# A change to a kernel

A Trainium2 kernel in raw Bass. Each change is traced through the code before it is run; then its result is given, and at the end why.

## The inputs

From the reference program:

~~~python
kernel_name = 'mk_perceiver_d2_seqx_r4_59ca26'
~~~

The reference program's inputs, by name, type and shape:

~~~text
x: float32 [4, 256, 256]
ctx_1024: float32 [4, 4096, 256]
mask_BxSxS2_ik1: int32 [4, 256, 4096]
L0_xattn_Wq: float32 [1024, 256]
L0_xattn_bq: float32 [1024]
L0_xattn_Wk: float32 [1024, 256]
L0_xattn_bk: float32 [1024]
L0_xattn_Wv: float32 [1024, 256]
L0_xattn_bv: float32 [1024]
L0_xattn_Wo: float32 [256, 1024]
L0_xattn_bo: float32 [256]
L0_attn_in_w: float32 [1024, 256]
L0_attn_conv_w: float32 [512, 1, 4]
L0_attn_conv_b: float32 [512]
L0_attn_xproj_w: float32 [48, 512]
L0_attn_dt_w: float32 [512, 16]
L0_attn_dt_b: float32 [512]
L0_attn_A_log: float32 [512, 16]
L0_attn_D: float32 [512]
L0_attn_out_w: float32 [256, 512]
L0_ffn_norm_gamma: float32 [256]
L0_ffn_slot_norm_gamma: float32 [256]
L0_ffn_slot_embeds: float32 [8, 128, 256]
L0_ffn_w1: float32 [8, 256, 1024]
L0_ffn_b1: float32 [8, 1024]
L0_ffn_w2: float32 [8, 1024, 256]
L0_ffn_b2: float32 [8, 256]
L1_xattn_Wq: float32 [256, 256]
L1_xattn_bq: float32 [256]
L1_xattn_Wk: float32 [256, 256]
L1_xattn_bk: float32 [256]
L1_xattn_Wv: float32 [256, 256]
L1_xattn_bv: float32 [256]
L1_xattn_Wo: float32 [256, 256]
L1_xattn_bo: float32 [256]
L1_attn_Wq: float32 [256, 256]
L1_attn_bq: float32 [256]
L1_attn_Wk: float32 [256, 256]
L1_attn_bk: float32 [256]
L1_attn_Wv: float32 [256, 256]
L1_attn_bv: float32 [256]
L1_attn_Wo: float32 [256, 256]
L1_attn_bo: float32 [256]
L1_ffn_w_gate: float32 [768, 256]
L1_ffn_w_up: float32 [768, 256]
L1_ffn_w_down: float32 [256, 768]
~~~

## The kernel

This version passes the check below. Parts that the changes do not touch are left out, as marked.

~~~python
from contextlib import ExitStack
import concourse.bass as bass
from concourse import mybir
F32 = mybir.dt.float32
F32R = mybir.dt.float32r
BF16 = mybir.dt.bfloat16
I32 = mybir.dt.int32
ALU = mybir.AluOpType
ACT = mybir.ActivationFunctionType
AX = mybir.AxisListType
RED = bass.bass_isa.ReduceOp
P = 128
BANK = 512
B = 4
S = 256
D = 256
S2 = 4096
KD = D // P
QT = S // P
NT = B * QT
TOK = B * S
LN_EPS = 1e-5
XN_DH = 16
XN_HEADS = 4
XN_GROUPS = D // XN_DH // XN_HEADS
class Stage:
    def __init__(self, k, name):
        self.sem = k.ctx.enter_context(k.nc.semaphore(name))
        self.count = 0
    def by(self, instruction, step=1):
        instruction.then_inc(self.sem, step)
        self.count += step
        return (self, self.count)
class Kernel:
    def __init__(self, nc, ctx, dram, out):
        self.nc, self.ctx, self.dram, self.out = nc, ctx, dram, out
        self.seen = {}
        self.pe, self.act, self.dve, self.pool, self.sp = nc.tensor, nc.scalar, nc.vector, nc.gpsimd, nc.sync
        self.stages = {}
    def sb(self, name, shape, dt=F32, *, scope=None):
        return (scope or self.ctx).enter_context(self.nc.sbuf_tensor(name, shape, dt))
    def stage(self, name):
        if name not in self.stages:
            self.stages[name] = Stage(self, name)
        return self.stages[name]
    def load(self, name, dst, src, queue=None, after=()):
        queue = queue or self.sp
        self.wait(queue, *after)
        return self.stage(name).by(queue.dma_start(dst, src), 16)
    def wait(self, engine, *marks):
        for mark in marks:
            if mark is None:
                continue
            stage, value = mark
            if self.seen.get((id(engine), stage), 0) < value:
                engine.wait_ge(stage.sem, value)
                self.seen[(id(engine), stage)] = value
def setup(k):
    k.X = k.sb("x_residual", [P, NT, D])
    k.PS = k.ctx.enter_context(k.nc.psum_tensor("psum", [P, 8, BANK], F32))
    k.bank_free = [None] * 8
    k.ident = k.sb("identity", [P, P])
# ... lines 63 to 70 left out
    cleared = consts.by(k.pool.memset(k.eps[:], LN_EPS))
    k.wait(k.pool, cleared)
    k.consts_ready = consts.by(k.pool.affine_select(
        out=k.ident[:], in_=k.ident[:], compare_op=ALU.not_equal, fill=1.0, base=0, pattern=[[-1, P]],
# ... lines 75 to 108 left out
def layer_norm(k, banks):
    ln = k.stage("ln_dve")
    for t in range(NT):
        k.wait(k.dve, k.x_ready[t])
        stats = ln.by(k.dve.bn_stats(k.stats[:, t, :], k.X[:, t, :]))
    k.wait(k.dve, stats)
    for t in range(NT):
        var = ln.by(k.dve.bn_aggr(k.mv[:, t, :], k.stats[:, t, :]))
    k.wait(k.act, var)
    root = k.stage("ln_act").by(k.act.activation(k.std[:], k.mv[:, :, 1], ACT.Sqrt, bias=k.eps[:, 0:1]))
    k.wait(k.dve, root)
    rstd = ln.by(k.dve.reciprocal(k.rstd[:], k.std[:]))
    k.wait(k.dve, rstd, var)
    k.y_ready = [ln.by(k.dve.tensor_scalar(k.Y[:, t, :], k.X[:, t, :], k.mv[:, t, 0:1], k.rstd[:, t:t + 1],
                                           ALU.subtract, ALU.mult)) for t in range(NT)]
    k.yt_ready = transposed(k, "yt", k.Y, k.y_ready, k.YT, banks)
def cross_attention_wide(k):
    DH, MASKED = 1024, -2.0 ** 15
    HK, CH = DH // P, S2 // BANK
    JC = BANK // P
    PIECES = 4
    scale = DH ** -0.5
    d = k.dram
    with ExitStack() as scope:
        def sb(name, shape, dt=F32):
            return k.sb("xw_" + name, shape, dt, scope=scope)
# ... lines 135 to 139 left out
        E = sb("scores", [P, 2, S2])
        wq, wk, wv, wo = (E[:, n // 2, n % 2 * HK * D:(n % 2 + 1) * HK * D].rearrange("p (k d) -> p k d", k=HK)
                          for n in range(4))
        ET = sb("weights_transposed", [P, 2, JC, P])
        A, M = sb("a", [P, KD, D]), sb("m", [P, KD, D])
        cq, u = sb("cq", [P, KD]), sb("u", [P, KD])
        small = sb("small", [P, 2, NT])
# ... lines 147 to 154 left out
        for name, tile in (("L0_xattn_Wq", wq), ("L0_xattn_Wk", wk)):
            w_in.append(k.load("xw_" + name, tile, d[name].rearrange("(k p) d -> p k d", p=P)))
        for name, tile in (("L0_xattn_bq", bq), ("L0_xattn_bk", bk), ("L0_xattn_bv", bv)):
            w_in.append(k.load("xw_" + name, tile[:], d[name], k.act))
        bo_in = k.load("xw_bo", bo[:], d["L0_xattn_bo"].rearrange("(a d) -> a d", a=1).partition_broadcast(P), k.act)
        ct_in, cn_in, mask_in = {}, {}, {}
        def load_ctxT(b, c, after=()):
            ct_in[b, c] = k.load(f"xw_ctxT{c}", ctxT[:, c, :, :],
                                 d["ctxT"][b].rearrange("(k p) s -> p k s", p=P)[:, :, c * BANK:(c + 1) * BANK],
                                 after=after)
        def load_ctxN(b, c, after=()):
            cn_in[b, c] = k.load(f"xw_ctxN{c}", ctxN[:, c, :, :],
                                 d["ctx_1024"][b, c * BANK:(c + 1) * BANK, :].rearrange("(j p) d -> p j d", p=P),
                                 after=after)
        def load_mask(i, after=()):
            mask_in[i] = k.load(f"xw_mask{i % 2}", mask[:, i % 2, :],
                                d["mask_BxSxS2_ik1"][i // QT, (i % QT) * P:(i % QT + 1) * P, :], after=after)
# ... lines 172 to 185 left out
        def folded(bank, left, right, out, after):
            k.wait(k.pe, k.bank_free[bank], *after)
            for c in range(KD):
                for h in range(HK):
                    last = k.pe.matmul(k.PS[:, bank, c * D:(c + 1) * D], left[:, h, c * P:(c + 1) * P], right[:, h, :],
                                       start=(h == 0), stop=(h == HK - 1))
            there = pe.by(last)
            k.wait(k.dve, there)
            k.bank_free[bank] = prep.by(k.dve.tensor_copy(out[:], k.PS[:, bank, :].rearrange("p (c n) -> p c n", c=KD)))
            return k.bank_free[bank]
# ... lines 196 to 208 left out
        n = 0
        for half in range(TOK // BANK):
            for c in range(KD):
                bank = 6 + n % 2
# ... lines 213 to 226 left out
        k.wait(k.dve, pe.by(last), vec_done)
        c_done = k.bank_free[5] = prep.by(k.dve.tensor_scalar(small[:, 0, :], k.PS[:, 5, 0:NT], beta[:, 0:1], -scale,
                                                              ALU.add, ALU.mult))
        k.wait(k.dve, c_done)
        fill_done = prep.by(k.dve.tensor_scalar(fill[:], small[:, 0, :], MASKED, None, ALU.add))
        M_done = folded(4, wv, wo, M, (wv_in, wo_in))
        k.wait(k.pe, k.bank_free[5], wide)
        for h in range(HK):
            last = k.pe.matmul(k.PS[:, 5, 0:D], bvB[:, h, :], wo[:, h, :], start=(h == 0), stop=(h == HK - 1))
        k.wait(k.dve, pe.by(last), bo_in)
        row = k.bank_free[5] = prep.by(k.dve.tensor_tensor(rowC[:], k.PS[:, 5, 0:D], bo[:], ALU.add))
        k.wait(k.pool, row, k.y_ready[NT - 1])
        plus = k.stage("xw_plus_pool")
        x_plus = [plus.by(k.pool.tensor_tensor(k.X[:, t, :], k.X[:, t, :], rowC[:], ALU.add)) for t in range(NT)]
        s_pe, s_dve, s_act = k.stage("xw_scores_pe"), k.stage("xw_scores_dve"), k.stage("xw_fill_act")
        t_pe, e_act = k.stage("xw_transposed_pe"), k.stage("xw_exp_act")
        t_act, t_dve = k.stage("xw_et_act"), k.stage("xw_et_dve")
        z_pe, z_act, z_dve = k.stage("xw_z_pe"), k.stage("xw_z_act"), k.stage("xw_z_dve")
        E_free, exp_done, scores_read = [A_done, row], {}, {}
        peaks_done, peak_done, exp_piece = {}, {}, {}
        S_BANKS, T_BANKS, Z_BANK, ZT_BANK, O_BANK = (0, 1, 2), (3, 4), 5, 6, 7
        ET_free = [None, None]
        count = {"s": 0, "t": 0}
        def scores(i):
            b = i // QT
            k.wait(k.act, E_free[i % 2], fill_done)
            filled = s_act.by(k.act.activation(E[:, i % 2, :], k.zero[:, 0:1].to_broadcast([P, S2]), ACT.Identity,
                                               bias=fill[:, i:i + 1]))
            for c in range(CH):
# ... lines 256 to 261 left out
                there = s_pe.by(last)
                if i % QT == QT - 1 and b + 1 < B:
                    load_ctxT(b + 1, c, after=(there,))
                k.wait(k.dve, there, filled, mask_in[i])
# ... lines 266 to 272 left out
        def exponentials(i, piece):
            if piece == 0:
                k.wait(k.dve, peaks_done[i])
                peak_done[i] = s_dve.by(k.dve.tensor_reduce(neg[:, i:i + 1], peaks[:, i % 2, :], AX.X, ALU.max,
                                                            negate=True))
            k.wait(k.act, peak_done[i], scores_read.get(i - 2))
            part = E[:, i % 2, piece * S2 // PIECES:(piece + 1) * S2 // PIECES]
            exp_done[i] = exp_piece[i, piece] = e_act.by(k.act.activation(
                part, part, ACT.Exp, bias=neg[:, i:i + 1], accum_out=sums[:, i % 2, piece:piece + 1]))
        def reciprocal_sum(i):
            k.wait(k.dve, exp_done[i])
            k.wait(k.dve, s_dve.by(k.dve.tensor_reduce(total[:, i:i + 1], sums[:, i % 2, :], AX.X, ALU.add)))
            scores_read[i] = s_dve.by(k.dve.reciprocal(rinv[:, i:i + 1], total[:, i:i + 1]))
        def weighted(i):
            b = i // QT
            et_ready = {}
            def turn(c):
                bank, slot = T_BANKS[c % 2], c % 2
                k.wait(k.pe, k.bank_free[bank], exp_piece[i, c * PIECES // CH])
                for j in range(JC):
                    at = c * BANK + j * P
                    last = k.pe.transpose(k.PS[:, bank, j * P:(j + 1) * P], E[:, i % 2, at:at + P], k.ident[:])
                there = t_pe.by(last)
                if c == CH - 1:
# ... lines 297 to 303 left out
            for c in range(CH):
# ... lines 305 to 307 left out
                for j in range(JC):
                    last = k.pe.matmul(k.PS[:, Z_BANK, 0:D], ET[:, c % 2, j, :], ctxN[:, c, j, :],
                                       start=(c + j == 0), stop=(c == CH - 1 and j == JC - 1))
                there = ET_free[c % 2] = z_pe.by(last)
                if i % QT == QT - 1 and b + 1 < B:
                    load_ctxN(b + 1, c, after=(there,))
                if i + 1 < NT and c >= CH - 2 - PIECES and c < CH - 2:
                    exponentials(i + 1, c - (CH - 2 - PIECES))
                if c == 1:
# ... lines 317 to 320 left out
            for c in range(KD):
                last = k.pe.transpose(k.PS[:, ZT_BANK, c * P:(c + 1) * P], z[:, c * P:(c + 1) * P], k.ident[:])
            z_free[0] = z_pe.by(last)
            k.wait(k.dve, z_free[0], zt_free[0])
# ... lines 325 to 331 left out
            k.x_ready[i] = k.bank_free[O_BANK] = z_dve.by(
                k.dve.tensor_tensor(k.X[:, i, :], k.X[:, i, :], k.PS[:, O_BANK, 0:D], ALU.add))
        z_free, zt_free = [None], [None]
        for i in range(NT):
# ... lines 336 to 343 left out
def mixer(k):
    DI, N, RANK, TAPS = 512, 16, 16, 4
    DT, PAD = DI // P, TAPS - 1
    HALF = 2 * S
    NQ = 2
    NU = N // NQ
    DECAYS, STATES = 3, 5
    AHEAD, BEHIND = 2, 2
    d = k.dram
    with ExitStack() as scope:
        def sb(name, shape, dt=F32):
            return k.sb("mx_" + name, shape, dt, scope=scope)
        out_w = sb("out_w", [P, DT, D])
        conv_w, conv_b = sb("conv_w", [P, DT, TAPS]), sb("conv_b", [P, DT])
        dt_w, dt_b = sb("dt_w", [P, DI]), sb("dt_b", [P, DT])
        A, skip = sb("a", [P, DT, N]), sb("skip", [P, DT])
        Bb, Cb = sb("b_all_channels", [P, N, HALF]), sb("c_all_channels", [P, N, HALF])
        in_w = Bb[:].rearrange("p n t -> p (n t)")[:, 0:2 * KD * DI].rearrange("p (k n) -> p k n", k=KD)
        xproj = Bb[:, N - 1, :].rearrange("p (k n) -> p k n", k=DT)
        xpad = Cb[:].rearrange("p n t -> p (n t)")[:, 0:2 * B * (PAD + S)].rearrange("p (a b s) -> p a b s", a=2, b=B)
        U = sb("u", [P, DT, TOK])
        gate = [k.Y[:].rearrange("p t d -> p (t d)")[:, i * TOK:(i + 1) * TOK] for i in range(2)]
        gate += [k.YT[:, 0, :], k.YT[:, 1, :]]
        delta = sb("delta", [P, DT, TOK])
        du = sb("du", [P, 2, HALF])
        xdbl = sb("dt_b_c", [P, TOK])
        decay, state = sb("decay", [P, DECAYS, NQ, HALF]), sb("state", [P, STATES, NQ, HALF])
        clear = k.stage("mx_clear")
        clear.by(k.pool.memset(xproj, 0.0))
        clear.by(k.pool.memset(dt_w[:], 0.0))
        cleared = clear.by(k.pool.memset(xpad[:, :, :, 0:PAD], 0.0))
        in_ready = k.load("mx_in_w", in_w, d["L0_attn_in_wT"].rearrange("(k p) n -> p k n", p=P))
        small = []
        for name, tile in (("conv_w", conv_w), ("conv_b", conv_b), ("dt_b", dt_b), ("D", skip), ("A_log", A)):
            small.append(k.load("mx_" + name, tile[:], d["L0_attn_" + name], k.act))
        small.append(k.load("mx_xproj", xproj[:, :, 0:RANK + 2 * N], d["L0_attn_xproj_wT"].rearrange(
            "(k p) n -> p k n", p=P), after=(cleared,)))
        small.append(k.load("mx_dt_w", dt_w[0:RANK, :], d["L0_attn_dt_wT"]))
        out_ready = k.load("mx_out_w", out_w[:], d["L0_attn_out_wT"].rearrange("(k p) n -> p k n", p=P))
        layer_norm(k, [0, 1, 2, 3])
        pe, act, dve, pool = (k.stage("mx_" + n) for n in ("pe", "act", "dve", "pool"))
        turn = [0]
        def bank():
            turn[0] += 1
            return (0, 1, 4, 5)[turn[0] % 4]
        context = context_projection(k, sb, (2, 3, 6, 7))
        def fill_in(pieces):
            for _ in range(pieces):
                next(context, None)
        xpad_free = [None, None]
        u_ready, gate_ready = [], []
        yt = [m for half in k.yt_ready for m in half]
        for m in range(2 * DT):
            slot = m % 2
            copied, held = [], []
            for half in range(2):
                b = bank()
                held.append(b)
                k.wait(k.pe, in_ready, k.bank_free[b], *yt)
                for kd in range(KD):
# ... lines 404 to 406 left out
                if m < DT:
                    k.wait(k.act, there, cleared, xpad_free[slot])
                    k.bank_free[b] = act.by(k.act.copy(xpad[:, slot, 2 * half:2 * half + 2, PAD:],
                                                       k.PS[:, b, :].rearrange("p (b s) -> p b s", b=2)))
                    copied.append(k.bank_free[b])
            if m == 2 * DT - 2:
                late = held
# ... lines 414 to 419 left out
            for mm, half, b in gates:
                k.wait(k.act, there)
                k.bank_free[b] = act.by(k.act.activation(gate[mm - DT][:, half * BANK:(half + 1) * BANK],
                                                         k.PS[:, b, :], ACT.Silu))
                gate_ready.append(k.bank_free[b])
            if m < DT:
                u = U[:, m, :].rearrange("p (b s) -> p b s", b=B)
                k.wait(k.dve, *copied, *small)
                tap = dve.by(k.dve.tensor_scalar(u, xpad[:, slot, :, 0:S], conv_w[:, m, 0:1], conv_b[:, m:m + 1],
                                                 ALU.mult, ALU.add))
                for j in range(1, TAPS):
                    k.wait(k.dve, tap)
                    tap = dve.by(k.dve.scalar_tensor_tensor(u, xpad[:, slot, :, j:j + S], conv_w[:, m, j:j + 1], u,
                                                            ALU.mult, ALU.add))
                xpad_free[slot] = tap
                k.wait(k.act, tap)
                u_ready.append(act.by(k.act.activation(U[:, m, :], U[:, m, :], ACT.Silu)))
                fill_in(2)
        fill_in(4)
        for half in range(2):
            b = bank()
            k.wait(k.pe, k.bank_free[b], *u_ready, *small)
            for m in range(DT):
                last = k.pe.matmul(k.PS[:, b, :], xproj[:, m, :], U[:, m, half * BANK:(half + 1) * BANK],
                                   start=(m == 0), stop=(m == DT - 1))
            k.wait(k.dve, pe.by(last))
            xdbl_ready = k.bank_free[b] = dve.by(k.dve.tensor_copy(xdbl[:, half * BANK:(half + 1) * BANK],
                                                                   k.PS[:, b, :]))
        k.wait(k.act, *small)
        k.wait(k.dve, act.by(k.act.activation(A[:], A[:], ACT.Exp)))
        A_ready = dve.by(k.dve.tensor_scalar(A[:], A[:], -1.0, None, ALU.mult))
        delta_ready = []
        for m in range(DT):
            lo = 4 * (m % 2)
            fill_in(2)
            e, w, lw = (Cb[:, N - 2 * (3 * (m % 2) + i + 1):N - 2 * (3 * (m % 2) + i), :].rearrange("p a t -> p (a t)")
                        for i in range(3))
            x = k.PS[:, lo:lo + 2, :].rearrange("p a t -> p (a t)")
            k.wait(k.pe, k.bank_free[lo], k.bank_free[lo + 1], xdbl_ready)
            for half in range(2):
                last = k.pe.matmul(k.PS[:, lo + half, :], dt_w[:, m * P:(m + 1) * P],
                                   xdbl[:, half * BANK:(half + 1) * BANK], start=True, stop=True)
            there = pe.by(last)
            k.wait(k.act, there, *delta_ready[m - 2:m - 1])
            size = act.by(k.act.activation(e, x, ACT.Abs, bias=dt_b[:, m:m + 1]))
            k.wait(k.act, size)
            e_done = act.by(k.act.activation(e, e, ACT.Exp, scale=-1.0))
            k.wait(k.dve, there, size)
            relu = dve.by(k.dve.tensor_scalar(delta[:, m, :], x, dt_b[:, m:m + 1], 0.0, ALU.add, ALU.max))
            k.bank_free[lo] = k.bank_free[lo + 1] = relu
            k.wait(k.dve, e_done)
            w_done = dve.by(k.dve.tensor_scalar(w, e, 1.0, None, ALU.add))
            k.wait(k.act, w_done)
            ln_done = act.by(k.act.activation(lw, w, ACT.Ln))
            k.wait(k.dve, ln_done, w_done)
            rest = dve.by(k.dve.scalar_tensor_tensor(w, w, 1.0, e, ALU.subtract, ALU.subtract))
            k.wait(k.dve, rest, relu)
            full = dve.by(k.dve.tensor_tensor(lw, lw, w, ALU.subtract))
            k.wait(k.dve, full)
            delta_ready.append(dve.by(k.dve.tensor_tensor(delta[:, m, :], delta[:, m, :], lw, ALU.add)))
        spread_pe, spread_act = k.stage("mx_spread_pe"), k.stage("mx_spread_act")
        decay_act, decay_pool = k.stage("mx_decay_act"), k.stage("mx_decay_pool")
        in_pool, scan_dve, out_dve = k.stage("mx_in_pool"), k.stage("mx_scan_dve"), k.stage("mx_out_dve")
        sum_pe, gated = k.stage("mx_sum_pe"), k.stage("mx_gated_dve")
        spread_ready, in_used, out_used = {}, {}, {}
        def spread(half, q):
            for n in range(q * NQ, (q + 1) * NQ):
                for row, dst, used in ((RANK + n, Bb, in_used.get(q)), (RANK + N + n, Cb, out_used.get(q))):
                    b = turn[0] % 2
                    turn[0] += 1
                    k.wait(k.pe, k.bank_free[b], xdbl_ready)
                    there = spread_pe.by(k.pe.matmul(k.PS[:, b, :], k.ident[:, row:row + 1].to_broadcast([P, P]),
                                                     xdbl[:, half * HALF:(half + 1) * HALF], start=True, stop=True))
                    k.wait(k.act, there, used, *delta_ready)
                    spread_ready[half, q] = k.bank_free[b] = spread_act.by(k.act.copy(dst[:, n, :], k.PS[:, b, :]))
        units = [(half, m, q) for half in range(2) for m in range(DT) for q in range(NU)]
        decay_free, state_free, du_ready, decay_ready = [None] * DECAYS, [None] * STATES, {}, {}
        in_done, C_ready, G_ready = {}, {}, {}
        def prepare(i):
            half, m, q = units[i]
            tokens = slice(half * HALF, (half + 1) * HALF)
            if q == 0:
                k.wait(k.pool, delta_ready[m], *u_ready, in_done.get(i - NU - 1))
                du_ready[half, m] = in_pool.by(k.pool.tensor_tensor(du[:, m % 2, :], delta[:, m, tokens],
                                                                    U[:, m, tokens], ALU.mult))
            k.wait(k.act, A_ready, delta_ready[m], delta_ready[-1], decay_free[i % DECAYS])
            for j in range(NQ):
                exped = decay_act.by(k.act.activation(decay[:, i % DECAYS, j, :], delta[:, m, tokens], ACT.Exp,
                                                      scale=A[:, m, q * NQ + j:q * NQ + j + 1]))
            k.wait(k.pool, exped)
            starts = decay[:, i % DECAYS, :, :].rearrange("p n (b s) -> p n b s", b=2)[:, :, :, 0]
            decay_ready[i] = decay_pool.by(k.pool.memset(starts, 0.0))
            k.wait(k.pool, du_ready[half, m], spread_ready[half, q], state_free[i % STATES])
            in_done[i] = in_used[q] = in_pool.by(k.pool.tensor_tensor(
                state[:, i % STATES, :, :], du[:, m % 2, None, :].to_broadcast([P, NQ, HALF]),
                Bb[:, q * NQ:(q + 1) * NQ, :], ALU.mult))
        def recur(i):
            half, m, q = units[i]
            h = state[:, i % STATES, :, :]
            flat = h.rearrange("p n t -> p (n t)")
            k.wait(k.dve, in_done[i], decay_ready[i])
            scanned = scan_dve.by(k.dve.tensor_tensor_scan(flat, decay[:, i % DECAYS, :, :].rearrange("p n t -> p (n t)"),
                                                           flat, 0.0, ALU.mult, ALU.add))
            decay_free[i % DECAYS] = scanned
            k.wait(k.dve, scanned, spread_ready[half, q])
            out = out_used[q] = out_dve.by(k.dve.tensor_tensor(h, h, Cb[:, q * NQ:(q + 1) * NQ, :], ALU.mult))
            C_ready[i] = out
        def total(i):
            half, m, q = units[i]
            out = C_ready[i]
            acc = 4 + (i // NU) % 2
            k.wait(k.pe, out, k.bank_free[acc])
            for j in range(NQ):
                last = k.pe.matmul(k.PS[:, acc, :], k.ident[:], state[:, i % STATES, j, :], start=(q + j == 0),
                                   stop=(q == NU - 1 and j == NQ - 1))
            summed = state_free[i % STATES] = sum_pe.by(last)
            if q == NU - 1:
                tokens = slice(half * HALF, (half + 1) * HALF)
                k.wait(k.dve, summed, du_ready[half, m], *gate_ready)
                y = gated.by(k.dve.scalar_tensor_tensor(U[:, m, tokens], U[:, m, tokens], skip[:, m:m + 1],
                                                        k.PS[:, acc, :], ALU.mult, ALU.add))
                k.bank_free[acc] = y
                k.wait(k.dve, y)
                G_ready[half, m] = gated.by(k.dve.tensor_tensor(U[:, m, tokens], U[:, m, tokens], gate[m][:, tokens],
                                                                ALU.mult))
        for q in range(NU):
            spread(0, q)
        for i in range(-AHEAD, len(units) + BEHIND):
            new = i + AHEAD
            if 0 <= new < len(units):
                if units[new][0] == 1 and units[new][1] == 0:
                    spread(1, units[new][2])
                prepare(new)
            if 0 <= i < len(units):
                fill_in(1)
                recur(i)
                fill_in(1)
            if 0 <= i - BEHIND:
                total(i - BEHIND)
        fill_in(len(units) * 4)
        done = k.stage("mx_out_pe")
        for t in range(NT):
            b = 6 + t % 2
            k.wait(k.pe, out_ready, k.bank_free[b], *(G_ready[t * P // HALF, m] for m in range(DT)))
            for m in range(DT):
                last = k.pe.matmul(k.PS[:, b, 0:D], U[:, m, t * P:(t + 1) * P], out_w[:, m, :], start=(m == 0),
                                   stop=(m == DT - 1))
            k.wait(k.dve, done.by(last))
            k.x_ready[t] = k.bank_free[b] = k.stage("mx_x_dve").by(
                k.dve.tensor_tensor(k.X[:, t, :], k.X[:, t, :], k.PS[:, b, 0:D], ALU.add))
    k.nc.all_engine_barrier()
def soft_moe(k):
    E, HID = 8, 1024
    HM = HID // P
    SLOTS = E * P
    NORM_MIN = 1e-12
    scale = float(D) ** 0.5
    d = k.dram
    with ExitStack() as scope:
        def sb(name, shape, dt=F32):
            return k.sb("moe_" + name, shape, dt, scope=scope)
# ... lines 581 to 585 left out
        b1, b2 = sb("b1", [P, E, HM]), sb("b2", [P, E, D])
        mix, mixT = sb("mix", [P, 2, SLOTS]), sb("mix_transposed", [P, E, TOK])
        mix_neg, mix_sum, mix_r = sb("mix_neg_max", [P, NT]), sb("mix_sum", [P, NT]), sb("mix_rsum", [P, NT])
        fill = sb("fill", [P, 2, TOK])
        fill_neg, fill_sum, fill_r = (sb(n, [P, E, B]) for n in ("fill_neg_max", "fill_sum", "fill_rsum"))
        fillT = sb("fill_transposed", [P, NT, P])
        slot_in = sb("slot_inputs", [P, 2, KD, B * P])
        H = sb("hidden", [P, HM, B * P])
        EO = sb("expert_out", [P, E, B, D])
# ... lines 595 to 601 left out
        def load_expert(e, h_done=None, eo_done=None):
            w1_in[e] = k.load(f"moe_w1_{e % 2}", w1[:, e % 2, :, :],
                              d["L0_ffn_w1"][e].rearrange("(k p) h -> p k h", p=P), after=(h_done,))
            w2_in[e] = k.load(f"moe_w2_{e % 2}", w2[:, e % 2, :, :],
                              d["L0_ffn_w2"][e].rearrange("(k p) n -> p k n", p=P), after=(eo_done,))
# ... lines 607 to 631 left out
        TURN, GO = (4, 5), (6, 7)
        turns, gos, hs = [0], [0], [0]
        def logits(stationary, moving, tile):
            k.wait(k.pe, k.bank_free[0], k.bank_free[1], *ready)
            for half in range(2):
                for kd in range(KD):
                    last = k.pe.matmul(k.PS[:, half, :], stationary[:, kd, tile * P:(tile + 1) * P],
                                       moving[:, kd, half * BANK:(half + 1) * BANK], start=(kd == 0), stop=(kd == KD - 1))
            return pe.by(last), k.PS[:, 0:2, :].rearrange("p a n -> p (a n)")
        def turned(sources, dst, after, dst_free, engine):
# ... lines 642 to 644 left out
            for j, src in enumerate(sources):
                last = k.pe.transpose(k.PS[:, bank, j * P:(j + 1) * P], src, k.ident[:])
            there = pe.by(last)
            k.wait(engine, there, *dst_free)
# ... lines 649 to 656 left out
        def mix_weights(t):
            there, L = logits(k.YT, slotsT, t)
            k.wait(k.dve, there)
            peak = dve.by(k.dve.tensor_reduce(mix_neg[:, t:t + 1], L, AX.X, ALU.max, negate=True))
            k.wait(k.act, peak, mix_free[t % 2])
            exped = act.by(k.act.activation(mix[:, t % 2, :], L, ACT.Exp, bias=mix_neg[:, t:t + 1],
                                            accum_out=mix_sum[:, t:t + 1]))
            k.bank_free[0] = k.bank_free[1] = mixed[t] = exped
            k.wait(k.dve, exped)
            mix_r_ready[t] = dve.by(k.dve.reciprocal(mix_r[:, t:t + 1], mix_sum[:, t:t + 1]))
        mix_r_ready = {}
        def mix_turned(t):
            for g in range(E // 4):
                there, mark = turned([mix[:, t % 2, e * P:(e + 1) * P] for e in range(4 * g, 4 * g + 4)],
                                     mixT[:, 4 * g:4 * g + 4, t * P:(t + 1) * P], (mixed[t],), (), k.dve)
                mixT_ready.append(mark)
            mix_free[t % 2] = there
        fill_free, filled, slot_ready = [None, None], {}, {}
        fillT_free, slot_in_free = [None], [None, None]
        fillT_ready = {}
        def fill_weights(e):
            there, L = logits(slotsT, k.YT, e)
            k.wait(k.dve, there)
            peak = dve.by(k.dve.tensor_reduce(fill_neg[:, e, :], L.rearrange("p (b s) -> p b s", b=B), AX.X, ALU.max,
                                              negate=True))
            k.wait(k.act, peak, fill_free[e % 2])
            for b in range(B):
# ... lines 684 to 691 left out
        def fill_turned(e):
            marks = []
            for g in range(NT // 4):
                there, mark = turned([fill[:, e % 2, t * P:(t + 1) * P] for t in range(4 * g, 4 * g + 4)],
                                     fillT[:, 4 * g:4 * g + 4, :], (filled[e],), (fillT_free[0],), k.dve)
                marks.append(mark)
            fill_free[e % 2] = there
            fillT_ready[e] = marks
# ... lines 700 to 729 left out
        def outputs(e, batches):
            for b in batches:
# ... lines 732 to 740 left out
                EO_ready[e, b] = k.bank_free[bank] = dve.by(k.dve.tensor_tensor(EO[:, e, b, :], k.PS[:, bank, 0:D],
                                                                                b2[:, e, :], ALU.add))
            H_free[0] = there
            return there
# ... lines 745 to 772 left out
def context_scratch(k):
    dram = k.nc.dram_tensor
    k.K_parts = dram("k_parts", (B, 3, D, S2), BF16, kind="Internal").ap()
    k.V_all = dram("v_all", (B, XN_GROUPS, P, S2 // P, XN_HEADS * XN_DH), F32, kind="Internal").ap()
    k.context_stored = {}
def split_words(k, hi_mark_stage, lo_mark_stage, x, hi, lo, hi_engine, lo_engine, after, free=()):
    k.wait(hi_engine, *after, *free)
    hi_done = hi_mark_stage.by(hi_engine.copy(hi, x) if hi_engine is k.act else hi_engine.tensor_copy(hi, x))
    k.wait(lo_engine, hi_done, *after, *free)
    return hi_done, lo_mark_stage.by(lo_engine.tensor_tensor(lo, x, hi.bitcast(F32), ALU.subtract))
def products(k, out, left, right, **group):
    terms = [(l[i], r[j]) for l, r in zip(left, right) for i, j in ((0, 0), (0, 1), (1, 0))]
    for n, (l, r) in enumerate(terms):
        last = k.pe.matmul(out, l, r, start=(n == 0), stop=(n == len(terms) - 1), **group)
    return last
def context_projection(k, sb, banks):
    CH, JC = S2 // BANK, BANK // P
# ... lines 790 to 796 left out
    V = sb("ctx_v", [P, XN_GROUPS, JC, XN_HEADS * XN_DH])
# ... lines 798 to 808 left out
    def fetch(i):
        if i >= len(chunks):
            return
        b, c = chunks[i]
        chunk_in[i] = k.load("ctx_chunk", ctxT[:], d["ctxT"][b].rearrange("(k p) s -> p k s", p=P)
                             [:, :, c * BANK:(c + 1) * BANK], after=chunk_free[0])
    def divide(i):
        split[i] = split_words(k, act, pool, ctxT[:], ctx2[:, i % 2, 0, :, :], ctx2[:, i % 2, 1, :, :], k.act, k.pool,
                               (chunk_in[i],), (words_free[i % 2],))
        chunk_free[0] = split[i]
    pending = []
    def advance():
        for steps in list(pending):
            steps.pop(0)()
            if not steps:
                pending.remove(steps)
    def k_piece(i, m, bank):
# ... lines 826 to 828 left out
        there = pe.by(products(k, x, [[wk2[:, a, kd, m * P:(m + 1) * P] for a in range(2)] for kd in range(KD)],
                               [[ctx2[:, i % 2, a, kd, :] for a in range(2)] for kd in range(KD)]))
        def rounded(n, there):
            k.wait(k.act, there, parts_free[slot] if n == 0 else None)
            return act.by(k.act.activation(parts[:, slot, n, :], x, ACT.Identity, bias=bk[:, m:m + 1]))
        state = [rounded(0, there)]
        def next_part(n):
            k.wait(k.pe, state[0])
            left = pe.by(k.pe.matmul(x, minus[:], parts[:, slot, n - 1, :], start=False, stop=True,
                                     skip_group_check=True))
            state[0] = rounded(n, left)
            if n == 2:
                k.bank_free[bank] = state[0]
                parts_free[slot] = k.context_stored["k", b, m, c] = k.load(
                    f"ctx_k_store{slot}", k.K_parts[b, :, m * P:(m + 1) * P, c * BANK:(c + 1) * BANK].rearrange(
                        "a p s -> p a s"), parts[:, slot, :, :], after=(state[0],))
# ... lines 845 to 853 left out
        there = words_free[i % 2] = pe.by(last)
# ... lines 855 to 880 left out
def cross_attention_narrow(k):
    G, HG, DH = XN_GROUPS, XN_HEADS, XN_DH
    W = 32
    KT = S2 // P
    STEPS = KT // 2
    PART_ROWS = 6 * DH
    ROWS = PART_ROWS + 3
    Q_PART, K_PART = (0, 1, 2, 0, 1, 0), (0, 0, 0, 1, 1, 2)
    HALVES = 2
    CH = S2 // BANK
    scale = DH ** -0.5
    d = k.dram
    Qd = k.nc.dram_tensor("q_parts", (3, D, TOK), BF16, kind="Internal").ap()
# ... lines 894 to 898 left out
    with ExitStack() as scope:
        def sb(name, shape, dt=F32):
            return k.sb("xn_" + name, shape, dt, scope=scope)
# ... lines 902 to 904 left out
        Q, K = sb("q_stack", [P, G * HG, TOK], BF16), sb("k_stack", [P, 2, HG, S2], BF16)
# ... lines 906 to 913 left out
        O, OT = sb("o", [P, QT, D]), sb("o_transposed", [P, KD, S])
# ... lines 915 to 928 left out
        def load_keys(n, half, after=()):
            b, g = groups[n]
            cols = slice(half * S2 // HALVES, (half + 1) * S2 // HALVES)
            stored = [k.context_stored["k", b, g * HG * DH // P, c] for c in range(CH)]
            for t in range(6):
                src = k.K_parts[b, K_PART[t], g * HG * DH:(g + 1) * HG * DH, cols].rearrange("(h i) s -> i h s", h=HG)
                K_in[n, half] = k.load(f"xn_keys{n % 2}{half}", K[t * DH:(t + 1) * DH, n % 2, :, cols], src,
                                       after=(*after, *stored))
        def load_values(n):
            b, g = groups[n]
            stored = [k.context_stored["v", b, c] for c in range(CH)]
            V_in[n] = k.load("xn_values", Vin[:], k.V_all[b, g], after=(Vin_free[0], *stored))
            k.wait(k.pool, V_in[n], V_free[n % 2], consts)
            V_ready[n] = Vin_free[0] = k.stage("xn_v_pool").by(k.pool.tensor_copy(
                V[:, n % 2, :, :, 0:DH], Vin[:].rearrange("p t (h n) -> p t h n", h=HG)))
        for half in range(HALVES):
# ... lines 945 to 952 left out
        for half in range(TOK // BANK):
# ... lines 954 to 976 left out
        MAX_BANKS, EXP_BANKS, ACC, MISC = (0, 1, 2), (3, 4, 5), 6, 7
        max_pe, max_dve = k.stage("xn_max_pe"), k.stage("xn_max_dve")
        exp_pe, exp_act = k.stage("xn_exp_pe"), k.stage("xn_exp_act")
        sum_pe, shift = k.stage("xn_sum_pe"), k.stage("xn_shift")
        out_pe, out_act, out_dve = k.stage("xn_out_pe"), k.stage("xn_out_act"), k.stage("xn_out_dve")
        turn = {"max": 0, "exp": 0}
        peaks_done, shift_ready, weights_ready, weights_free = {}, {}, {}, [None] * (2 * HG)
        def maxima(n, j, q, c):
            b, g = groups[n]
            bank = MAX_BANKS[turn["max"] % 3]
            turn["max"] += 1
            k.wait(k.pe, k.bank_free[bank], Q_in, K_in[n, c * HALVES // CH])
            there = max_pe.by(k.pe.matmul(
                k.PS[:, bank, :], Q[0:PART_ROWS, g * HG + j, b * S + q * P:b * S + (q + 1) * P],
                K[0:PART_ROWS, n % 2, j, c * BANK:(c + 1) * BANK], start=True, stop=True))
            k.wait(k.dve, there)
            peaks_done[n] = k.bank_free[bank] = max_dve.by(k.dve.tensor_reduce(
                peaks[:, n % 2, j, q, c:c + 1], k.PS[:, bank, :], AX.X, ALU.max))
# ... lines 995 to 1049 left out
        O_free, OT_free, sums_free = [None], [None], [None]
        def normalised(n, summed):
            b, g = groups[n]
            V_free[n % 2] = summed
            k.wait(k.act, summed, sums_free[0])
            copied = k.bank_free[ACC] = out_act.by(k.act.copy(sums[:], k.PS[:, ACC, 0:S]))
            k.wait(k.pe, copied, k.bank_free[MISC])
# ... lines 1057 to 1060 left out
            turned = k.PS[:, MISC, 0:QT * P].rearrange("p (q h w) -> p q h w", q=QT, h=HG)
            k.wait(k.dve, out_dve.by(k.dve.reciprocal(rsum[:], turned[:, :, :, DH])))
            for q in range(QT):
                mark = k.bank_free[MISC] = out_dve.by(k.dve.tensor_tensor(
# ... lines 1065 to 1095 left out
        for half in range(HALVES):
# ... lines 1097 to 1101 left out
        N = len(groups)
# ... lines 1103 to 1124 left out
def causal_attention(k):
    d = k.dram
    scale = D ** -0.5
    HIDDEN = -3.0e38
    with ExitStack() as scope:
        def sb(name, shape, dt=F32):
            return k.sb("ca_" + name, shape, dt, scope=scope)
# ... lines 1132 to 1135 left out
        A, AT = sb("weights", [P, NT, S]), sb("weights_transposed", [P, NT, S])
        neg, total, rsum = sb("neg_max", [P, NT]), sb("sum", [P, NT]), sb("rsum", [P, NT])
        O, OT = sb("o", [P, NT, D]), sb("o_transposed", [P, KD, TOK])
# ... lines 1139 to 1151 left out
        def bank():
            turn[0] += 1
            return turn[0] % 8
        k.wait(k.dve, *w_in)
        bq_scaled = dve.by(k.dve.tensor_scalar(bq[:], bq[:], scale, None, ALU.mult))
        for half in range(TOK // BANK):
# ... lines 1158 to 1224 left out
def quantised_mlp(k):
    I, BLOCK = 768, 32
    IT = I // P
    ROUND = 1.5 * 2.0 ** 23
    W_MAX, A_MAX, U_STEPS, SCALE_MIN = 7.0, 32767.0, 65536.0, 1e-12
    d = k.dram
    with ExitStack() as scope:
        def sb(name, shape, dt=F32):
            return k.sb("ml_" + name, shape, dt, scope=scope)
        w_up, w_gate, w_down = sb("w_up", [P, IT, D]), sb("w_gate", [P, IT, D]), sb("w_down", [P, KD, I])
        upT, gateT, downT = sb("up_t", [P, KD, I]), sb("gate_t", [P, KD, I]), sb("down_t", [P, IT, D])
        NB = IT * D // BLOCK
# ... lines 1237 to 1249 left out
        for n, (w, _) in enumerate(ws):
# ... lines 1251 to 1253 left out
            k.wait(k.dve, w_in[n])
            k.wait(k.dve, wd.by(k.dve.tensor_reduce(s, blocks, AX.X, ALU.max, apply_absolute_value=True)))
            k.wait(k.dve, wd.by(k.dve.tensor_scalar(s, s, 1.0 / W_MAX, SCALE_MIN, ALU.mult, ALU.max)))
            k.wait(k.pool, wd.by(k.dve.reciprocal(r, s)), w_in[n])
            spread = (P, NB, BLOCK)
            k.wait(k.pool, wp.by(k.pool.tensor_tensor(blocks, blocks, r[:, :, None].to_broadcast(spread), ALU.mult)))
            k.wait(k.pool, wp.by(k.pool.tensor_scalar(flat, flat, ROUND, None, ALU.add)))
            k.wait(k.pool, wp.by(k.pool.tensor_scalar(flat, flat, ROUND, W_MAX, ALU.subtract, ALU.min)))
            k.wait(k.pool, wp.by(k.pool.tensor_scalar(flat, flat, -W_MAX - 1.0, None, ALU.max)))
            w_ready.append(wp.by(k.pool.tensor_tensor(blocks, blocks, s[:, :, None].to_broadcast(spread), ALU.mult)))
# ... lines 1264 to 1266 left out
        def bank():
            turn[0] += 1
            return turn[0] % 6
        def turned(w, n, rows, cols, dst):
            marks = []
            for c in range(cols):
                for r0 in range(0, rows, 3):
                    b, width = bank(), min(3, rows - r0)
                    k.wait(k.pe, k.bank_free[b], w_ready[n])
                    for j in range(width):
                        last = k.pe.transpose(k.PS[:, b, j * P:(j + 1) * P], w[:, r0 + j, c * P:(c + 1) * P], k.ident[:])
                    k.wait(k.act, pe.by(last))
                    k.bank_free[b] = act.by(k.act.copy(dst[:, c, r0 * P:(r0 + width) * P], k.PS[:, b, 0:width * P]))
                    marks.append(k.bank_free[b])
            return marks[-1]
# ... lines 1282 to 1301 left out
        def quantise(v, n, ready):
            k.wait(k.act, ready, round_ready)
            mark = act.by(k.act.activation(v, v, ACT.Identity, bias=round_col[:, 0:1], scale=scales[:, n, 1:2]))
            k.wait(k.dve, mark)
            mark = dve.by(k.dve.tensor_scalar(v, v, ROUND, A_MAX, ALU.subtract, ALU.min))
            k.wait(k.dve, mark)
            return dve.by(k.dve.tensor_scalar(v, v, -A_MAX - 1.0, scales[:, n, 0:1], ALU.max, ALU.mult))
# ... lines 1309 to 1370 left out
def store(k):
    done = k.load("x_stored", k.out.rearrange("b (q p) d -> p (b q) d", p=P), k.X[:], after=k.x_ready)
    k.wait(k.sp, done)
LAYERS = [cross_attention_wide, mixer, soft_moe, cross_attention_narrow, causal_attention,
          quantised_mlp]
def program(nc, dram, out, upto=6):
    with ExitStack() as ctx:
        k = Kernel(nc, ctx, dram, out)
        setup(k)
        context_scratch(k)
        for layer in LAYERS[:upto]:
            layer(k)
        store(k)
# ... lines 1384 to 1402 left out
def kernel(**inputs):
    import concourse.bacc as bacc
    from concourse.bass_utils import run_bass_kernel_spmd
    arrays = host_layout(inputs)
    nc = bacc.Bacc("TRN2", target_bir_lowering=False, num_devices=1)
    dram = {name: nc.dram_tensor("in_" + name, a.shape, mybir.dt.from_np(a.dtype), kind="ExternalInput").ap()
            for name, a in arrays.items()}
    out = nc.dram_tensor("out_x", (B, S, D), F32, kind="ExternalOutput").ap()
    program(nc, dram, out)
    result = run_bass_kernel_spmd(nc, [{"in_" + name: a for name, a in arrays.items()}], core_ids=[0])
    return result.results[0]["out_x"]
~~~

## The check

Each version is built for the chip and then run in the instruction-level simulator with its race detector on. The run must end, and the outputs must be finite and agree with the reference within bounds. A version can fail by a data race, a semaphore race, a deadlock, NaN or inf, wrong values, a read of memory that it has not written, or a refusal by the build. The simulator fills memory that was never written with NaN and refuses most reads of bytes that still belong to an earlier tile.

## Change 1, to the kernel above

~~~diff
--- before.py
+++ after.py
@@ -360,14 +360,17 @@
         Bb, Cb = sb("b_all_channels", [P, N, HALF]), sb("c_all_channels", [P, N, HALF])
         in_w = Bb[:].rearrange("p n t -> p (n t)")[:, 0:2 * KD * DI].rearrange("p (k n) -> p k n", k=KD)
         xproj = Bb[:, N - 1, :].rearrange("p (k n) -> p k n", k=DT)
+        COPY = P // 2
         xpad = Cb[:].rearrange("p n t -> p (n t)")[:, 0:2 * B * (PAD + S)].rearrange("p (a b s) -> p a b s", a=2, b=B)
         U = sb("u", [P, DT, TOK])
         gate = [k.Y[:].rearrange("p t d -> p (t d)")[:, i * TOK:(i + 1) * TOK] for i in range(2)]
         gate += [k.YT[:, 0, :], k.YT[:, 1, :]]
         delta = sb("delta", [P, DT, TOK])
         du = sb("du", [P, 2, HALF])
-        xdbl = sb("dt_b_c", [P, TOK])
+        xwords = sb("dt_b_c_words", [P, TOK], F32R)
+        pick = sb("selector", [P, COPY], F32R)
         decay, state = sb("decay", [P, DECAYS, NQ, HALF]), sb("state", [P, STATES, NQ, HALF])
+        xdbl = decay[:, 0, :, :].rearrange("p n t -> p (n t)")
         clear = k.stage("mx_clear")
         clear.by(k.pool.memset(xproj, 0.0))
         clear.by(k.pool.memset(dt_w[:], 0.0))
@@ -376,8 +379,10 @@
         small = []
         for name, tile in (("conv_w", conv_w), ("conv_b", conv_b), ("dt_b", dt_b), ("D", skip), ("A_log", A)):
             small.append(k.load("mx_" + name, tile[:], d["L0_attn_" + name], k.act))
-        small.append(k.load("mx_xproj", xproj[:, :, 0:RANK + 2 * N], d["L0_attn_xproj_wT"].rearrange(
-            "(k p) n -> p k n", p=P), after=(cleared,)))
+        for at in (0, COPY):
+            both_copies = k.load("mx_xproj", xproj[:, :, at:at + RANK + 2 * N], d["L0_attn_xproj_wT"].rearrange(
+                "(k p) n -> p k n", p=P), after=(cleared,))
+        small.append(both_copies)
         small.append(k.load("mx_dt_w", dt_w[0:RANK, :], d["L0_attn_dt_wT"]))
         out_ready = k.load("mx_out_w", out_w[:], d["L0_attn_out_wT"].rearrange("(k p) n -> p k n", p=P))
         layer_norm(k, [0, 1, 2, 3])
@@ -432,10 +437,10 @@
                     tap = dve.by(k.dve.scalar_tensor_tensor(u, xpad[:, slot, :, j:j + S], conv_w[:, m, j:j + 1], u,
                                                             ALU.mult, ALU.add))
                 xpad_free[slot] = tap
+                fill_in(2)
                 k.wait(k.act, tap)
                 u_ready.append(act.by(k.act.activation(U[:, m, :], U[:, m, :], ACT.Silu)))
-                fill_in(2)
-        fill_in(4)
+        fill_in(2)
         for half in range(2):
             b = bank()
             k.wait(k.pe, k.bank_free[b], *u_ready, *small)
@@ -443,15 +448,18 @@
                 last = k.pe.matmul(k.PS[:, b, :], xproj[:, m, :], U[:, m, half * BANK:(half + 1) * BANK],
                                    start=(m == 0), stop=(m == DT - 1))
             k.wait(k.dve, pe.by(last))
-            xdbl_ready = k.bank_free[b] = dve.by(k.dve.tensor_copy(xdbl[:, half * BANK:(half + 1) * BANK],
-                                                                   k.PS[:, b, :]))
+            cols = slice(half * BANK, (half + 1) * BANK)
+            xdbl_ready = dve.by(k.dve.tensor_copy(xdbl[:, cols], k.PS[:, b, :]))
+            k.wait(k.dve, dve.by(k.dve.tensor_copy(xwords[:, cols], k.PS[:, b, :])))
+            words_ready = k.bank_free[b] = dve.by(k.dve.tensor_tensor(
+                xwords[COPY:, cols], k.PS[COPY:, b, :], xwords[COPY:, cols].bitcast(F32), ALU.subtract))
+        pick_ready = dve.by(k.dve.tensor_tensor(pick[:], k.ident[:, 0:COPY], k.ident[:, COPY:], ALU.add))
         k.wait(k.act, *small)
         k.wait(k.dve, act.by(k.act.activation(A[:], A[:], ACT.Exp)))
         A_ready = dve.by(k.dve.tensor_scalar(A[:], A[:], -1.0, None, ALU.mult))
         delta_ready = []
         for m in range(DT):
             lo = 4 * (m % 2)
-            fill_in(2)
             e, w, lw = (Cb[:, N - 2 * (3 * (m % 2) + i + 1):N - 2 * (3 * (m % 2) + i), :].rearrange("p a t -> p (a t)")
                         for i in range(3))
             x = k.PS[:, lo:lo + 2, :].rearrange("p a t -> p (a t)")
@@ -469,6 +477,7 @@
             k.bank_free[lo] = k.bank_free[lo + 1] = relu
             k.wait(k.dve, e_done)
             w_done = dve.by(k.dve.tensor_scalar(w, e, 1.0, None, ALU.add))
+            fill_in(2)
             k.wait(k.act, w_done)
             ln_done = act.by(k.act.activation(lw, w, ACT.Ln))
             k.wait(k.dve, ln_done, w_done)
@@ -487,9 +496,9 @@
                 for row, dst, used in ((RANK + n, Bb, in_used.get(q)), (RANK + N + n, Cb, out_used.get(q))):
                     b = turn[0] % 2
                     turn[0] += 1
-                    k.wait(k.pe, k.bank_free[b], xdbl_ready)
-                    there = spread_pe.by(k.pe.matmul(k.PS[:, b, :], k.ident[:, row:row + 1].to_broadcast([P, P]),
-                                                     xdbl[:, half * HALF:(half + 1) * HALF], start=True, stop=True))
+                    k.wait(k.pe, k.bank_free[b], words_ready, pick_ready)
+                    there = spread_pe.by(k.pe.matmul(k.PS[:, b, :], pick[:, row:row + 1].to_broadcast([P, P]),
+                                                     xwords[:, half * HALF:(half + 1) * HALF], start=True, stop=True))
                     k.wait(k.act, there, used, *delta_ready)
                     spread_ready[half, q] = k.bank_free[b] = spread_act.by(k.act.copy(dst[:, n, :], k.PS[:, b, :]))
         units = [(half, m, q) for half in range(2) for m in range(DT) for q in range(NU)]
@@ -523,16 +532,15 @@
             decay_free[i % DECAYS] = scanned
             k.wait(k.dve, scanned, spread_ready[half, q])
             out = out_used[q] = out_dve.by(k.dve.tensor_tensor(h, h, Cb[:, q * NQ:(q + 1) * NQ, :], ALU.mult))
-            C_ready[i] = out
+            k.wait(k.dve, out)
+            C_ready[i] = out_dve.by(k.dve.tensor_tensor(h[:, 0, :], h[:, 0, :], h[:, 1, :], ALU.add))
         def total(i):
             half, m, q = units[i]
             out = C_ready[i]
             acc = 4 + (i // NU) % 2
             k.wait(k.pe, out, k.bank_free[acc])
-            for j in range(NQ):
-                last = k.pe.matmul(k.PS[:, acc, :], k.ident[:], state[:, i % STATES, j, :], start=(q + j == 0),
-                                   stop=(q == NU - 1 and j == NQ - 1))
-            summed = state_free[i % STATES] = sum_pe.by(last)
+            summed = state_free[i % STATES] = sum_pe.by(k.pe.matmul(
+                k.PS[:, acc, :], k.ident[:], state[:, i % STATES, 0, :], start=(q == 0), stop=(q == NU - 1)))
             if q == NU - 1:
                 tokens = slice(half * HALF, (half + 1) * HALF)
                 k.wait(k.dve, summed, du_ready[half, m], *gate_ready)
@@ -542,13 +550,11 @@
                 k.wait(k.dve, y)
                 G_ready[half, m] = gated.by(k.dve.tensor_tensor(U[:, m, tokens], U[:, m, tokens], gate[m][:, tokens],
                                                                 ALU.mult))
-        for q in range(NU):
-            spread(0, q)
         for i in range(-AHEAD, len(units) + BEHIND):
             new = i + AHEAD
             if 0 <= new < len(units):
-                if units[new][0] == 1 and units[new][1] == 0:
-                    spread(1, units[new][2])
+                if units[new][1] == 0:
+                    spread(units[new][0], units[new][2])
                 prepare(new)
             if 0 <= i < len(units):
                 fill_in(1)
~~~

### Trace

1. The hunks, in order.
 - a) Allocation: `COPY = 64`. The tile `xdbl` becomes a view of `decay[:, 0, :, :]`. New tiles are `xwords` [128, 1024] F32R and `pick` [128, 64] F32R.
 - b) The `mx_xproj` load runs twice, at columns 0 and 64 of each 128-wide block of `xproj` (`Bb[:, 15, :]`), on one semaphore.
 - c) `fill_in(2)` moves before the Silu on U, and `fill_in(4)` becomes `fill_in(2)`.
 - d) The projection is evacuated into `xdbl` and `xwords`, a subtraction runs on partitions 64 and up, and `pick` is built.
 - e) `fill_in(2)` moves inside the delta loop, after `w_done`.
 - f) `spread` uses `pick` and `xwords` and waits on `words_ready, pick_ready`.
 - g) `recur` adds state row 1 into row 0. `total` issues one matmul instead of two.
 - h) `spread(0, q)` moves from a leading loop to just before `prepare`.

2. Space and shapes. One `decay` slot is NQ*HALF = 2*512 = 1024 fp32, which equals TOK, so the view fits. The old `xdbl` took 4096 B. The new tiles take 4096 + 256 B, a growth of 256 B per partition, too small to sum for.

3. Double load. Column ranges are 0..47 and 64..111 of 128, so they are disjoint and in bounds. Both DMAs increment one semaphore while in flight. The Trainium skill's DMA page warns that a partial count can be met by the other DMA's increments. Is a partial count waited on? `both_copies` is the second mark, (stage, 32), and 32 needs every increment of both. The mark at 16 is overwritten and never waited on. The queue waits on `cleared` before the first load, and the second follows it on the same queue, so the memset precedes both.

4. Contents of the projection. Output partitions 0..47 hold the wanted rows, 48..63 zeros, 64..111 the same rows again, 112..127 zeros. Do the extra rows disturb delta? `dt_w` is cleared and loaded only in rows 0..15, so partitions 64..111 are multiplied by zero and are finite. That closes it.

5. Evacuation, half 0. DVE copies the bank into `xdbl[:, 0:512]`, then into `xwords[:, 0:512]`, and waits on the second copy. It then writes `xwords[64:, cols]` as PSUM minus the rounded word. The operands are one PSUM and one SBUF tensor, both starting at partition 64, and the output also starts there, so the limit of one PSUM tensor input holds. The destination is SBUF. The read-after-write on one engine has its wait. `bank_free[b]` is the last mark, covering all three reads of the bank. Half 1 writes columns 512..1023 in the same way.

6. Selector. `pick` column r is identity column r plus identity column r+64: ones at partitions r and r+64. The rows used are 16+n and 32+n, at most 47, below 64. The product is therefore hi[r] + lo[r+64], and since both partitions hold the same projection value it restores x nearly to fp32. With the second copy missing it would be wrong, but step 3 supplies it. Both matmul operands are F32R and both were written by DVE into F32R tiles. The stationary operand is a step-0 broadcast, as the fp32 form had. The Trainium skill does not state a rule against this for F32R. The output is 512 fp32, one bank.

7. Does DVE read `k.ident` in order? The identity is made on pool. The context sum `z` is turned on PE with `k.ident` and DVE waits on that (`k.wait(k.dve, z_free[0], ...)`) in the previous layer. PE's own wait on `consts_ready` lies in unprinted lines, but the PE reads there already need it. DVE inherits the order.

8. The alias. Who overwrites `decay` slot 0, and when? `prepare(0)` on ACT writes `decay[:, 0, j, :]` after waiting on `delta_ready[m], delta_ready[-1]`. The list is complete, so `delta_ready[-1]` is the mark of m=3. The last reader of `xdbl` is the m=3 matmul pair, whose `there` precedes `relu` and that mark. The two `xdbl` copies precede PE through `xdbl_ready`. Could `spread(1, q)`, issued much later, still read the overwritten slot? It now reads `xwords`, which nothing else writes. Closed.

9. Waits of `spread`. PE waits on `words_ready` (half 1, highest of the subtractions) and on `pick_ready`, a later value on the same DVE stage, which covers both halves. The removed `xdbl_ready` wait concerned only `xdbl`, no longer read here.

10. Moved `spread(0, q)`. At new=0, the unit is (0,0,0), so `spread(0,0)` precedes `prepare(0)`. At new=7, `spread(0,7)` precedes `prepare(7)`. At new=8, m=1 and nothing is spread; `spread_ready[0,0]` exists. At new=32..39, half 1 is spread as before. `recur(0)` is issued when new=2, after its key. `in_used.get(q)` is None for each q of half 0, correct since no unit has read that row yet. For new=32, q=0, the last readers are `prepare(24)` and `recur(24)`, both issued. For new=39, q=7, unit 31 recurred when i=31, earlier.

11. Old tenants of Bb and Cb under `spread(0, q)`. Rows 0..3 held `in_w`, row 15 held `xproj`. Their PE reads precede xdbl and hence delta. Cb held `xpad` and the delta scratch. ACT waits on `*delta_ready` before each copy, closing all of them.

12. PSUM. `spread` uses banks 0/1 and accumulators 4/5; context is given 2,3,6,7. `spread` is now interleaved with an open group in bank 4, but in another bank. Unit 0 waits on `bank_free[4]`, left by the relu of m=3, which waited on ACT's Abs. q=0 starts the group, q=3 accumulates, q=7 stops; every q runs one matmul.

13. State sum. DVE multiplies, waits on `out`, then adds row 1 into row 0. Adding before the PE sum gives the same sum over n. Does the next pool writer of the slot overtake the DVE read of row 1? It waits on `state_free`, the PE matmul, which waited on `C_ready`, the add. `out_used[q]` remains the multiply, the only reader of Cb. At most five slots are in use and i-5 was totalled: at new=5, i=3, `total(1)` follows and `total(0)` was issued at i=2. The slot is covered.

14. Moved `fill_in`. Its bodies are partly left out. Every visible wait names a mark already issued, so a shift in issue position makes no cycle. Pieces before the loop drop from 20 to 18, while the loop still gives 128 and the tail 256. The 32 chunks would have to need over 400 pieces to be cut short; nothing printed suggests it.

15. Weighing. No certain fault emerged, and no possible race survived. The riskiest access is ACT's write of `decay` slot 0 over `xdbl`, closed by `k.wait(k.act, A_ready, delta_ready[m], delta_ready[-1], ...)`. A residual doubt is the F32R broadcast operand in the build. The forecast is that the version passes.

Verdict before the run: it passes the check (chance of passing: 88 in 100).

### Result

The version passed the check.

## Why change 1 passed

A near version failed with a semaphore race:

~~~text
SemaphoreRace: DVE (I-2062) waits for semaphore $154 mx_xproj >= 16, which can be met by SP (I-1964) (incremented it to 16) and also by SP (I-1965) (incremented it to 32): on hardware the wait may pass after either.
~~~

From that version to this one:

~~~diff
--- before.py
+++ after.py
@@ -381,6 +381,7 @@
             small.append(k.load("mx_" + name, tile[:], d["L0_attn_" + name], k.act))
         for at in (0, COPY):
-            small.append(k.load("mx_xproj", xproj[:, :, at:at + RANK + 2 * N], d["L0_attn_xproj_wT"].rearrange(
-                "(k p) n -> p k n", p=P), after=(cleared,)))
+            both_copies = k.load("mx_xproj", xproj[:, :, at:at + RANK + 2 * N], d["L0_attn_xproj_wT"].rearrange(
+                "(k p) n -> p k n", p=P), after=(cleared,))
+        small.append(both_copies)
         small.append(k.load("mx_dt_w", dt_w[0:RANK, :], d["L0_attn_dt_wT"]))
         out_ready = k.load("mx_out_w", out_w[:], d["L0_attn_out_wT"].rearrange("(k p) n -> p k n", p=P))
~~~

The easiest place to break is the pair of `xproj` loads. Both `k.load("mx_xproj", ...)` calls raise one semaphore by 16 each, and nothing orders their completions. The lines that keep this right assign the mark to `both_copies` on each trip and append it once, after the loop, so `small` holds only the value 32. Only both full increments can reach 32.

The near version appended inside the loop, so `small` also held the mark at 16. `k.wait(k.dve, *copied, *small)` then issued the wait the message names: "DVE (I-2062) waits for semaphore $154 mx_xproj >= 16", met by SP I-1964 or by I-1965. The deciding rule comes from the message: a wait must not be satisfiable by either of two unordered increments. The Trainium skill's DMA page supports it: engines' completions from two DMAs in flight can fill one count. In the near version a wait for 32 stands beside the one for 16, so stale data behind it is not shown (not run on a chip).

The view of `decay` slot 0 as `xdbl` holds because `prepare` makes ACT wait on `delta_ready[-1]`, which follows the last matmul reading `xdbl`, while `spread` now reads `xwords`.

The trace in hindsight. The forecast was right. Step 3 decided it: it named the shared semaphore and closed it with "The mark at 16 is overwritten and never waited on", which is exactly what the near version lacked. Step 8 closed the other real risk, the reuse of `decay` slot 0. Step 7 leaned partly on left-out lines for PE's wait on `consts_ready`, and step 14 on the left-out chunk list and context bodies. The pass settles, for the builder and simulator, the open doubt about the F32R `pick[:, row:row + 1].to_broadcast([P, P])` operand in steps 6 and 15; it says nothing about the chip.

To carry over. When one load is split into several DMAs on a shared semaphore, check that every consumer waits only for the final total, or that each increment an intermediate wait does not count is ordered after that wait or after the increments it counted.
